# A change to a kernel

A Trainium2 kernel in raw Bass. Each change is traced through the code before it is run; then its result is given, and at the end why.

## The inputs

From the reference program:

~~~python
kernel_name = 'mk_cond_resid_d4_seqx_r8_71c83c'
~~~

The reference program's inputs, by name, type and shape:

~~~text
x: float32 [128, 32, 256]
itok_B_1_198: int32 [128]
itok_Bx257_0_4111: int32 [128, 257]
itok_B_37_3939: int32 [128]
itok_B_0_7: int32 [128]
itok_B_0_6: int32 [128]
L0_cond_weights: float32 [200, 32, 32]
L1_cond_Wq: float32 [256, 256]
L1_cond_Wk: float32 [128, 256]
L1_cond_Wv: float32 [128, 256]
L1_cond_Wo: float32 [256, 256]
L1_cond_q_norm_scale: float32 [32]
L1_cond_k_norm_scale: float32 [32]
L1_cond_k_blocks: float32 [4112, 4, 16, 32]
L1_cond_v_blocks: float32 [4112, 4, 16, 32]
L2_cond_weights: float32 [8, 32, 32]
L3_cond_W: float32 [256, 256]
L3_cond_A: float32 [8, 16, 256]
L3_cond_Bm: float32 [8, 256, 16]
L3_cond_scalings: float32 [8]
~~~

## The kernel

This version passes the check below. Parts that the changes do not touch are left out, as marked.

~~~python
import math
from contextlib import ExitStack
import concourse.bass as bass
from concourse import mybir
def cond_resid_kernel(
    nc, x, cond, table, kvlen, subj, adapt, w0, wq, wk, wv, wo, qscale, kscale, k_blocks, v_blocks, w2, w3, a3, b3, s3, out
):
    f32, bf16, i32 = mybir.dt.float32, mybir.dt.bfloat16, mybir.dt.int32
    ALU = mybir.AluOpType
    ACT = mybir.ActivationFunctionType
    AX = mybir.AxisListType
    B, C, T = x.shape
    NBLK = table.shape[1]
    POOL_BLOCKS, G, BLOCK, HD = k_blocks.shape
    H = wq.shape[0] // HD
    HPG = H // G
# ... lines 17 to 21 left out
    GB = 8
    ROWS = GB * W
    NG = B // GB
    TB = 128 // C
    NT = B // TB
    NS = (C + BLOCK - 2) // BLOCK + 1
    NW = NS * B
# ... lines 29 to 37 left out
    x_t = x.rearrange("(n b) c t -> n (b c) t", b=TB)
    out_t = out.rearrange("(n b) c t -> n (b c) t", b=TB)
# ... lines 40 to 42 left out
    v_d = nc.dram_tensor("values_by_group", [NG, BLOCK, ROWS, KVD], f32, kind="Internal").ap()
    x1_d = nc.dram_tensor("x1_spill", [NT, 128, T], f32, kind="Internal").ap()
    w0_d = nc.dram_tensor("w0_picked", [B, C * C], f32, kind="Internal").ap()
    w2_d = nc.dram_tensor("w2_picked", [B, C * C], f32, kind="Internal").ap()
    new_d = nc.dram_tensor("written_blocks", [NW * BLOCK, 2 * KVD], f32, kind="Internal").ap()
    new_blocks = new_d.rearrange("(n o) c -> n (o c)", o=BLOCK)
    new_rows = new_d.rearrange("(s b o) c -> s b (o c)", b=B, o=BLOCK)
    ctx = ExitStack()
    with ctx:
# ... lines 52 to 72 left out
        wpick = [room[:, pick_at:pick_at + C * C], proom[:, 0:C * C]]
# ... lines 74 to 81 left out
        oT = [eroom[:, T * i:T * i + T].rearrange("p (h f t) -> p h f t", h=HPG, f=TB) for i in (6, 7)]
# ... lines 83 to 87 left out
        ident = sb("ident", [128, 128])
# ... lines 89 to 96 left out
        in_tile = sb("in_tile", [128, TB])
        of_tile = sb("of_tile", [128, NT])
        in_group = sb("in_group", [128, GB])
        of_group = sb("of_group", [128, NG])
# ... lines 101 to 129 left out
        tok = sb("tok", [128, 4, C])
# ... lines 131 to 141 left out
        rd_idx = sb("rd_idx", [128, 2, NG + 1], i32)
        adiag = sb("adiag", [128, 128])
        amask = sb("amask", [128, B])
# ... lines 145 to 154 left out
        bd = sb("bd", [128, NT, 128])
# ... lines 156 to 162 left out
        qT = [sb(f"qT{i}", [128, GB, HPG, C]) for i in range(2)]
# ... lines 164 to 167 left out
        rrep = sb("rrep", [128, 2, G * HD])
        norm = [sb(f"norm{i}", [128, TB * HPG * C]) for i in range(2)]
# ... lines 170 to 191 left out
        ps_t, ps_o, ps_m = ps[4], ps[5], [ps[6], ps[7]]
        NORM_AT = TB * HPG * C
# ... lines 194 to 197 left out
        s_pickw = [sem("w0_picked_out"), sem("w2_picked_out")]
        s_bd0 = [sem(f"bd0_part{i}_in") for i in range(4)]
        s_bd2, s_bdz = sem("bd2_in"), sem("bd_zeroed")
# ... lines 201 to 221 left out
        s_order = [sem(f"old_reordered{i}") for i in range(2)]
# ... lines 223 to 227 left out
            sem(n) for n in ("l0_done", "x1T_copied", "x1_turned", "kvq_projected", "kv_copied", "q_copied", "x1_copied"))
        s_kr, s_ms, s_rstd, s_rope = (sem(n) for n in ("k_roped", "ms_ready", "rstd_ready", "rope_op"))
        s_qk, s_max, s_exp, s_rec, s_rrep, s_pt, s_ptc, s_pv = (
            sem(n) for n in ("qk_done", "max_done", "exp_done", "rec_done", "rec_spread", "p_turned", "pT_copied", "pv_done"))
        s_nt, s_ntc = sem("norm_turned"), sem("norm_copied")
        s_oc, s_pen1, s_pen, s_qrd = (sem(n) for n in ("oT_copied", "pen_distance", "pen_ready", "q_roped"))
        s_full = [sem(f"misc_full{i}") for i in range(2)]
        s_empty = [sem(f"misc_empty{i}") for i in range(2)]
        def load_bd(queue, part):
            tiles = slice(part * NT // 4, part * NT // 4 + NT // 4)
            by_tile = w0_d.rearrange("(n f) (c d) -> f c n d", f=TB, d=C)
            for f in range(TB):
                queue.dma_start(bd[C * f:C * f + C, tiles, C * f:C * f + C], by_tile[f, :, tiles, :]).then_inc(s_bd0[part], 16)
        block = ctx.enter_context(nc.Block())
# ... lines 242 to 249 stand in the diff
        BANK = {"x4": 0, "qT": 0, "x3": 1, "x2": 1, "xa": 1, "k0": 0, "k1": 0, "k2": 0, "k3": 0}
        def fin_step(k):
            kind, lag = FIN[k % 4]
            n = (k - lag) // 4
# ... lines 254 to 267 stand in the diff
        place = {}
        served = [0, 0]
        for k in range(-8, LAST + 1):
            for step in fin_step(k) + prep_steps(k):
                bank = int(step[0][1]) % 2 if step in FIRST_KEYS else BANK[step[0]]
                place[step] = (bank, served[bank])
                served[bank] += 1
        PER_LOOP = [16, 12]
        LOOPS = B // 16 - 2
        EARLY = 4
        ROPE = 6
        def rope_of_tile(tile):
            return tile - 2
        def misc(step, it):
            bank, before = place[step]
            return bank, before + PER_LOOP[bank] * it
        def await_bank(eng, step, it):
            bank, before = misc(step, it)
            if not isinstance(before, int) or before > 0:
                eng.wait_ge(s_empty[bank], before)
        def await_step(eng, step, it):
            bank, before = misc(step, it)
            eng.wait_ge(s_full[bank], before + 1)
        def await_copied(eng, step, it):
            bank, before = misc(step, it)
            eng.wait_ge(s_empty[bank], before + 1)
        def await_keys(eng, grp, it):
            last = {place[(f"k{i}", grp)][0]: (f"k{i}", grp) for i in range(4)}
            for step in last.values():
                await_copied(eng, step, it)
        def reordered_piece(i, which, piece):
            at = slice(4 * piece, 4 * piece + 4)
            return (new[i][0:ROWS, at, which, :].rearrange("p o (g d) -> p g o d", g=G),
                    old[i][0:ROWS, which, :].rearrange("p (g o d) -> p g o d", g=G, o=BLOCK)[:, :, at, :])
        def pieces_in_slot(k, by_slot):
            if k in (2, 3):
                return 0, (2 * (k - 2), 2 * (k - 2) + 1)
            kk = k + EARLY
            if k < 4 or kk // 8 + 2 >= NG:
                return 0, ()
            return kk // 8 % 2, by_slot.get(k % 8, ())
        def await_refill(eng, k, it, values):
            kk = max(k, 0) + EARLY
            i, fills = kk // 8 % 2, it + kk // 16 + 1
            eng.wait_ge(s_gold[i], 32 * fills + 32)
            if values:
                eng.wait_ge(s_vst[i], 16 * fills)
            else:
                await_keys(eng, kk // 8, it)
# ... lines 317 to 325 left out
        def _(dve):
# ... lines 327 to 342 left out
            put(v.tensor_scalar(part_m[:, 1:2], part_i[:, :], TB - 1, None, ALU.bitwise_and))
# ... lines 344 to 355 left out
            put(v.tensor_scalar(in_tile[:, :], iota[:, 0:TB], part[:, 1:2], None, ALU.is_equal))
            put(v.tensor_scalar(of_tile[:, :], iota[:, 0:NT], part[:, 2:3], None, ALU.is_equal))
            put(v.tensor_scalar(in_group[:, :], iota[:, 0:GB], part[:, 3:4], None, ALU.is_equal))
            put(v.tensor_scalar(of_group[:, :], iota[:, 0:NG], part[:, 4:5], None, ALU.is_equal))
# ... lines 360 to 376 left out
            for s in range(NS):
                put(v.tensor_scalar(diag[:, s, :], ident[:, :], blk[:, s:s + 1], None, ALU.mult))
# ... lines 379 to 382 left out
            put(v.tensor_scalar(tok[:, 2, :], iota[:, 0:C], cf[:, 4:5], None, ALU.add))
            put(v.tensor_scalar(tok[:, 3, :], iota[:, 0:C], cf[:, 5:6], None, ALU.add))
            settled()
            for i in (1, 2):
                for f in range(TB):
                    put(v.tensor_scalar(spread[:, i, C * f:C * f + C], tok[:, i + 1, :], in_tile[:, f:f + 1], None, ALU.mult))
            mark["positions"] = done[0]
            dve.wait_ge(s_pick[0], 16)
            put(v.tensor_scalar(wpick[0][:, ::C + 1], wpick[0][:, ::C + 1], 1.0, None, ALU.add))
            mark["w0"] = done[0]
            for s in range(NS):
                put(v.tensor_scalar(vtmp[:, s, :], iota[:, BLOCK * s:BLOCK * s + BLOCK], cf[:, 1:2], None, ALU.subtract))
                put(v.tensor_scalar(number[:, s:s + 1], part[:, 0:1], float(B * s + 1), None, ALU.add))
# ... lines 396 to 399 left out
            put(v.tensor_scalar(vlow[:, :, :], vtmp[:, :, :], float(C), None, ALU.is_lt))
# ... lines 401 to 446 left out
            for s in range(NS):
                put(v.tensor_scalar(diag[:, s, :], ident[:, :], owner[:, s:s + 1], None, ALU.mult))
# ... lines 449 to 467 left out
            for i, bit in enumerate((3, 2, 1, 0)):
                width -= 2 ** bit
                at = tok[:, 0, 0:C] if bit == 0 else moved[:, i % 2, 0:width]
                width = C if bit == 0 else width
                put(v.tensor_tensor(step_up[:, 0:width], src[:, 2 ** bit:2 ** bit + width], src[:, 0:width], ALU.subtract))
                settled()
                put(v.scalar_tensor_tensor(at, step_up[:, 0:width], off_bits[:, bit:bit + 1], src[:, 0:width], ALU.mult, ALU.add))
                settled()
                src = at
            for f in range(TB):
                put(v.tensor_scalar(spread[:, 0, C * f:C * f + C], tok[:, 0, :], in_tile[:, f:f + 1], None, ALU.mult))
# ... lines 479 to 497 left out
            def rotate(src, cos_t, sin_t, index, i, parts=(0, 1)):
# ... lines 499 to 506 left out
                first = ROPE * index
                if 0 in parts:
                    v.tensor_tensor(shaped(rp[:, 0, :]), src, src, ALU.mult).then_inc(s_rope, 1)
                    dve.wait_ge(s_rope, first + 1)
                    v.tensor_reduce(rms[:, i, 0, :], rp[:, 0, :].rearrange("p (h d) -> p h d", d=HD), AX.X, ALU.add).then_inc(s_rope, 1)
                    dve.wait_ge(s_rope, first + 2)
                    v.tensor_scalar(rms[:, i, 1, :], rms[:, i, 0, :], 1.0 / HD, EPS, ALU.mult, ALU.add).then_inc(s_ms, 1)
                    v.tensor_tensor(shaped(rp[:, 1, :]), src, over_heads(cos_t, 0, HD), ALU.mult).then_inc(s_rope, 1)
                if 1 in parts:
                    v.tensor_tensor(cut(shaped(rp[:, 2, :]), 0, HALF), cut(src, HALF, HD), over_heads(sin_t, 0, HALF), ALU.mult).then_inc(s_rope, 1)
                    v.tensor_tensor(cut(shaped(rp[:, 2, :]), HALF, HD), cut(src, 0, HALF), over_heads(sin_t, HALF, HD), ALU.mult).then_inc(s_rope, 1)
                    dve.wait_ge(s_rope, first + 5)
# ... lines 519 to 525 left out
            def first_pieces(i):
                dve.wait_ge(s_gold[i], 32)
                dve.wait_ge(s_qp, 1 + QUERIES.index((23, NT - 1)[i]))
                for piece in range(4):
                    v.tensor_copy(*reordered_piece(i, 0, piece)).then_inc(s_order[i], 1)
# ... lines 531 to 552 left out
            def rope_step(cur, prev, lookup=None):
                if cur is not None:
# ... lines 555 to 565 left out
                if prev is not None:
# ... lines 567 to 569 left out
                if cur is not None:
# ... lines 571 to 573 left out
                if prev is not None:
                    kwait(inverse)
                    once = kop(v.tensor_tensor(kn[:, i, 4, :], kn[:, i, 1, :], kn[:, i, 3, :], ALU.mult))
                if cur is not None:
                    kop(v.tensor_tensor(shaped(rp[:, 2, :])[:, :, :, 0:HALF], src[:, :, :, HALF:HD], over_heads(sin_t, 0, HALF), ALU.mult))
                elif lookup is not None:
                    look_up_block(lookup)
                if prev is not None:
                    kwait(once)
                    twice = kop(v.tensor_tensor(kn[:, i, 5, :], kn[:, i, 4, :], kn[:, i, 3, :], ALU.mult))
                if cur is not None:
                    rotated = kop(v.tensor_tensor(shaped(rp[:, 2, :])[:, :, :, HALF:HD], src[:, :, :, 0:HALF], over_heads(sin_t, HALF, HD), ALU.mult))
                if prev is not None:
                    kwait(twice)
                    better = kop(v.scalar_tensor_tensor(kn[:, i, 6, :], kn[:, i, 5, :], -3.0, kn[:, i, 3, :], ALU.add, ALU.mult))
                if cur is not None and lookup is not None:
                    look_up_block(lookup)
                if cur is not None:
# ... lines 592 to 595 left out
                if prev is not None:
# ... lines 597 to 607 left out
                if lookup is not None:
                    look_up_owner(lookup)
            def rotate_queries(it, n, parts):
                at = 4 * it + n
                rotate(qs[n % 2][:, :].rearrange("p (g h d) -> p g h d", g=G, d=HD),
                       ctab[:, 0, bass.ds(at, 1), :], stab[:, 0, bass.ds(at, 1), :], rope_of_tile(at), n % 2, parts)
            def scale_queries(it, n):
                scale_by_rstd(qr[n % 2][:, :].rearrange("p (h g d) -> p g h d", g=G, d=HD), s_qrd, rope_of_tile(4 * it + n), n % 2)
            def look_up_reads():
# ... lines 617 to 629 left out
                put(v.tensor_scalar(adiag[:, :], ident[:, :], cf[:, 2:3], None, ALU.mult))
                mark["reads"] = done[0]
            def reads_out():
                dve.wait_ge(s_reads, 1)
                put(v.tensor_copy(rd_idx[0:ROWS, :, 0:NG], ps[7][0:ROWS, 0:2 * NG].rearrange("p (j n) -> p j n", j=2)))
                put(v.tensor_copy(rd_idx[0:ROWS, 0, NG:NG + 1], ps[7][0:ROWS, NG - 1:NG]))
                mark["second"] = done[0]
                dve.wait_ge(s_scal, 16)
                put(v.tensor_scalar(amask[:, :], ps[7][:, 128:128 + B], part[:, 5:6], scal_col[:, :], ALU.is_equal, ALU.mult))
                mark["amask"] = done[0]
            for p in range(NT // 2):
# ... lines 641 to 645 left out
                if p == 2:
                    dve.wait_ge(s_pick[1], 16)
                    put(v.tensor_scalar(wpick[1][:, ::C + 1], wpick[1][:, ::C + 1], 1.0, None, ALU.add))
# ... lines 649 to 660 left out
            settled()
            band(0)
            first_pieces(0)
            dve.wait_ge(s_zfill, 16)
            rope_step(NT // 2, None)
            rope_step(NT // 2 + 1, NT // 2)
            rope_step(None, NT // 2 + 1)
            kwait(kops[0])
            first_pieces(1)
            def copy_keys(it, k):
                for kind, n in prep_steps(k):
                    bank, _ = misc((kind, n), it)
                    if kind in ("k0", "k1", "k2", "k3"):
                        await_step(dve, (kind, n), it)
# ... lines 675 to 680 stand in the diff
                    dve.wait_ge(s_qk, 8 * it + k // 2 + 1)
                    for half in range(2):
                        v.tensor_reduce(nmax[:, k // 2 % 2, 2 * half:2 * half + 2], ps_u[half][:, :, 0:KEYS], AX.X, ALU.max,
                                        negate=True).then_inc(s_max, 1)
                if k % 2 == 0 and 0 <= k // 2 - 1 < B // 2:
                    j = k // 2 - 1
                    dve.wait_ge(s_exp, b)
                    v.reciprocal(rrec[:, j % 2, :], rsum[:, j % 2, :]).then_inc(s_rec, 1)
                    dve.wait_ge(s_rec, 8 * it + j + 1)
                    if j >= 2:
                        dve.wait_ge(s_nt, 8 * it + j - 1)
                    v.tensor_copy(rrep[:, j % 2, :].rearrange("p (g d) -> p g d", g=G),
                                  rrec[:, j % 2, :].unsqueeze(2).broadcast_to([128, G, HD])).then_inc(s_rrep, 1)
                if k % 4 == 2 and 0 <= (k - 6) // 4 < NT:
                    n = (k - 6) // 4
                    dve.wait_ge(s_ntc, 4 * it + n + 1)
                    dve.wait_ge(s_pv, 8 * it + 2 * n + 2)
# ... lines 698 to 710 stand in the diff
                    rotate_queries(it, n, (1,))
                for n in rope_tiles(k, 0):
                    if k < 4:
                        dve.wait_ge(s_qc, QUERIES.index(n) + 1)
                    else:
                        dve.wait_ge(s_q[n % 2], 16 * (2 * it + n // 2) - 16)
                    rotate_queries(it, n, (0,))
                if k < 0:
# ... lines 719 to 729 stand in the diff
                        dve.wait_ge(s_x1[n % 4], 16 * (it + n // 4) + 16)
                        await_step(dve, (kind, n), it)
                        v.tensor_tensor(x2s[n % 2][:, :], ps_m[bank][:, 0:T], xin[n % 4][:, :], ALU.add).then_inc(s_empty[bank], 1)
                    if kind == "xa":
                        await_step(dve, (kind, n), it)
                        v.tensor_tensor(xam[n % 2][:, :].rearrange("p (f t) -> p f t", f=TB),
                                        ps_m[bank][:, 0:128].rearrange("p (f t) -> p f t", f=TB),
                                        amask[:, bass.ds(16 * it + 4 * n, TB)].unsqueeze(2).broadcast_to([128, TB, C]),
# ... lines 738 to 743 stand in the diff
            made = [0]
            def make(ins):
                made[0] += 1
                ins.then_inc(s_cchain, 1)
            def settled():
                pool.wait_ge(s_cchain, made[0])
            make(pool.memset(zcol[:, :], 0.0))
            make(pool.memset(ident[:, :], 0.0))
            make(pool.iota(iota_i[:, :], pattern=[[1, NW]], base=0, channel_multiplier=0))
            make(pool.iota(part_i[:, :], pattern=[[0, 1]], base=0, channel_multiplier=1))
            settled()
            make(pool.affine_select(out=ident[:, :], in_=ident[:, :], compare_op=ALU.not_equal, fill=1.0, base=0,
                                    pattern=[[-1, 128]], channel_multiplier=1))
            assert made[0] == cmark_iota
# ... lines 758 to 778 left out
            sel_v = mask_sel[:, :, :].rearrange("p s (f h t) -> p (s f) h t", h=HPG, t=C)
            make(pool.affine_select(out=sel_v, in_=sel_v, compare_op=ALU.not_equal, fill=NEG, base=0,
                                    pattern=[[-C, TB], [0, HPG], [-1, C]], channel_multiplier=1))
            assert made[0] == cmark_all
            pool.wait_ge(s_dset, mark["base"])
            for i in range(2):
                if i == 1:
                    pick_weights(1, s_subj, subj_i, w2)
                    pool.wait_ge(s_pickw[0], 16)
# ... lines 788 to 795 left out
            for r in range(2):
                at = wnat[:, 12 + 3 * r, :]
                pool.tensor_tensor(out=at, in0=at, in1=ident[:, :], op=ALU.add).then_inc(s_w3i, 1)
# ... lines 799 to 828 left out
            def gather_new(i, g2, reordered):
                stage_index(i, 1, g2)
                pool.wait_ge(s_gix[1], g2 - 1)
                pool.wait_ge(s_order[i], reordered)
# ... lines 833 to 854 left out
            for i in range(2):
                pool.wait_ge(s_order[i], 8)
# ... lines 857 to 860 left out
            def slot(it, k):
                b = 16 * it + k
                for n in rope_tiles(k, 0):
# ... lines 864 to 872 left out
                i, j, grp = (kk // 8) % 2, kk % 8, kk // 8 + 2
                if j == 4 and k > 0 and grp < NG:
                    fills = it + kk // 16 + 1
                    pool.wait_ge(s_gnew[i], 16 * fills)
                    gather_new(i, 2 * it + grp, 8 * fills + 8)
                if k % 8 == 5 and k >= 0 and k // 8 + 4 < NG:
# ... lines 879 to 881 left out
        def _(sp):
            column = "(b u) -> b u"
            sp.dma_start(kvlen_i[:, :], kvlen.rearrange(column, u=1)).then_inc(s_len, 16)
            sp.dma_start(cond_i[:, :], cond.rearrange(column, u=1)).then_inc(s_cond, 16)
            sp.dma_start(table_i[:, :], table).then_inc(s_tab, 16)
            sp.dma_start(subj_i[:, :], subj.rearrange(column, u=1)).then_inc(s_subj, 16)
            for u in range(4):
                sp.dma_start(xin[u][:, :], x_t[u, :, :]).then_inc(s_xin[u], 16)
            sp.wait_ge(s_dset, mark["w0"])
            sp.dma_start(w0_d, wpick[0][:, :]).then_inc(s_pickw[0], 16)
            sp.wait_ge(s_bdz, 1)
            sp.wait_ge(s_pickw[0], 16)
            load_bd(sp, 0)
            def past_waits():
                sp.sem_inc(s_sp_passed, 1)
            for n in range(NT):
                u = n % 4
                if n + 4 < NT:
                    sp.wait_ge(s_l0, n + 1)
                    sp.dma_start(xin[u][:, :], x_t[n + 4, :, :]).then_inc(s_xin[u], 16)
                sp.wait_ge(s_x1c, n + 1)
                sp.dma_start(x1_d[n, :, :], x1s[u][:, :]).then_inc(s_spill[u], 16)
                if n == 5:
                    for c in range(2):
                        sp.dma_start(wnat[:, 18 + c, :].rearrange("p (a r) -> p a r", a=NA),
                                     b3[:, 128 * c:128 * c + 128, :].rearrange("a o r -> o a r")).then_inc(s_ab, 16)
                if n == 12:
                    sp.wait_ge(s_dset, mark["w1"])
                    sp.dma_start(w2_d, wpick[1][:, :]).then_inc(s_pickw[1], 16)
            def store_values(i, g):
                sp.dma_start(v_d[g, :, :, :].rearrange("o r d -> r o d"), new[i][0:ROWS, :, 1, :]).then_inc(s_vst[i], 16)
            def load_values(i, g):
                by_key = v_d[g, :, :, :].rearrange("o (w f) d -> (o w) (f d)", f=GB)
                for c in range(2):
                    sp.dma_start(vg[i][:, c, :, :].rearrange("p f d -> p (f d)"), by_key[HK * c:HK * c + HK, :]).then_inc(s_vin[i], 16)
            for u in range(2):
                sp.sem_inc(s_out[u], 16)
            for i, n in enumerate(QUERIES):
# ... lines 920 to 925 stand in the diff
            sp.wait_ge(s_vst[0], 16)
            load_values(0, 0)
            for u in range(SPILLS):
                sp.wait_ge(s_qsp[u], 16 * len(spilled[u::SPILLS]))
            for u in range(4):
                sp.wait_ge(s_spill[u], 16 * (NT // 4))
            for u in range(4):
# ... lines 933 to 939 stand in the diff
                        sp.dma_start(qs[n % 2][:, :], q_d[4 * it + n + 2, :, :]).then_inc(s_q[n % 2], 16)
                if k in (5, 11) or k > 11 and k % 8 == 3 and grp < NG:
                    sp.wait_ge(s_vst[grp % 2], 16 * (it + grp // 2) + 16)
                    if grp >= 2:
                        past_waits()
                        sp.wait_ge(s_pv, 8 * it + GB // 2 * (grp - 1))
                    past_waits()
                    load_values(grp % 2, 2 * it + grp)
                for kind, n in fin_step(k):
                    if kind == "x2" and n + 4 < NT:
                        await_copied(sp, (kind, n), it)
                        sp.dma_start(xin[n % 4][:, :], x1_d[4 * it + n + 4, :, :]).then_inc(s_x1[n % 4], 16)
                    if kind == "x4":
                        await_copied(sp, (kind, n), it)
                        sp.dma_start(out_t[4 * it + n, :, :], x4s[n % 2][:, :]).then_inc(s_out[n % 2], 16)
                if k % 8 == 5 and k > 0 and k // 8 + 2 < NG:
                    grp = k // 8 + 2
                    sp.wait_ge(s_gnew[grp % 2], 16 * (it + grp // 2) + 16)
                    past_waits()
                    store_values(grp % 2, 2 * it + grp)
            run_slots(sp, slot)
            for u in range(2):
                sp.wait_ge(s_out[u], 16 * (NT // 2) + 16)
        @block.scalar
        def _(act):
# ... lines 965 to 967 left out
            a.activation(bd[:, :, :].rearrange("p n d -> p (n d)"), zcol[:, :].broadcast_to([128, NT * 128]), ACT.Copy).then_inc(s_bdz, 1)
# ... lines 969 to 974 left out
            for at, w, s_w in ((4, wq, s_wq), (8, wo, s_wo), (12, w3, s_w3)):
                for r in range(2):
                    rows = w[128 * r:128 * r + 128, :]
                    act.dma_start(wnat[:, at + 2 * r:at + 2 * r + 2, :], rows.rearrange(halves, c=2)).then_inc(s_w, 16)
            act.dma_start(wnat[:, 16:18, :], a3.rearrange("a r (c d) -> (a r) c d", c=2)).then_inc(s_ab, 16)
            def copy_weights(i, dst, src):
                act.wait_ge(s_wt, i + 1)
                a.activation(dst[:, :, :].rearrange("p c o -> p (c o)"), src[:, :], ACT.Copy).then_inc(s_wtc, 1)
# ... lines 983 to 985 left out
            act.wait_ge(s_pickw[0], 16)
# ... lines 987 to 994 left out
            a.activation(trig[:, 0, :, :], trig[:, 0, :, :], ACT.Copy, scale=-2.0, bias=1.0).then_inc(s_trig, 1)
            def permute_base(i, j):
                act.wait_ge(s_bg[2 * i + j], 16)
                a.activation(new[i][:, :, j, :].rearrange("p o (g d) -> p g o d", g=G),
                             old[i][:, j, :].rearrange("p (g o d) -> p g o d", g=G, o=BLOCK), ACT.Copy).then_inc(s_perm, 1)
# ... lines 1000 to 1002 left out
            def copy_x1T(n):
# ... lines 1004 to 1006 left out
                a.activation(x1T_tile(n).rearrange("p c t -> p (c t)"), ps[n % 2][:, 0:T], ACT.Copy).then_inc(s_xtc, 1)
            def copy_kv_x1(n):
# ... lines 1009 to 1013 left out
                a.activation(kv_tile(n), ps[4 + n % 2][:, 0:2 * KVD], ACT.Copy).then_inc(s_kvc, 1)
                if n >= 4:
                    act.wait_ge(s_spill[n % 4], 16 * (n // 4))
                a.activation(x1s[n % 4][:, :], ps[2 + n % 2][:, 0:T], ACT.Copy).then_inc(s_x1c, 1)
# ... lines 1018 to 1029 left out
            def regroup_wo():
                act.wait_ge(s_wo, 32)
                act.wait_ge(s_wt, 1)
                for r in range(2):
                    a.activation(wnat[:, 2 * r:2 * r + 2, :].rearrange("p h (g d) -> p h g d", g=G),
                                 wnat[:, 8 + 2 * r:10 + 2 * r, :].rearrange("p b c -> p (b c)").rearrange("p (g h d) -> p h g d", g=G, h=HPG),
                                 ACT.Copy).then_inc(s_woh, 1)
            LATE_WEIGHTS = {8: (2, woT, ps[7]), 10: (3, w3T, ps[6]), 12: (4, abT, ps[7])}
            a.activation(qr[1][:, :], zcol[:, :].broadcast_to([128, T]), ACT.Copy).then_inc(s_zero, 1)
# ... lines 1039 to 1043 left out
            for n in range(NT):
                if n + 1 < NT:
                    copy_x1T(n + 1)
                copy_kv_x1(n)
                if n % 2 == 1:
                    square_keys(n // 2)
                elif n > 0:
                    root(n // 2 - 1)
                if n == 5:
                    regroup_wo()
                if n in LATE_WEIGHTS:
                    copy_weights(*LATE_WEIGHTS[n])
            root(NT // 2 - 1)
            def first_pieces(i):
# ... lines 1058 to 1064 stand in the diff
                    act.wait_ge(s_qsp[spilled.index(n) % SPILLS], 16 * (spilled.index(n) // SPILLS))
                if n >= 4 and 8 <= spilled.index(n) < SPILLS:
                    act.wait_ge(s_spill[spilled.index(n) - 8], 16 * (NT // 4))
                a.activation(q1_tile(n), ps[i % 2][:, 0:T], ACT.Copy).then_inc(s_qc, 1)
                if i == 0:
                    act.wait_ge(s_dset, mark["second"])
                a.activation(pens[:, i, :], keypos[:, :], ACT.Square, bias=tok_off[:, i:i + 1]).then_inc(s_pen1, 1)
                if n == 1:
                    root(NT // 2)
                if n < 2:
                    act.wait_ge(s_qc, i + 1)
                    squares(NT // 2 + n, q1s[n].rearrange("p (g h d) -> p g h d", g=G, d=HD))
# ... lines 1077 to 1091 stand in the diff
                        act.wait_ge(s_rec, 8 * it + k // 2 - 1)
                        act.wait_ge(s_pt, 16 * it + k - 2)
                    act.wait_ge(s_max, 16 * it + k + half + 1)
                    for i in range(2):
                        g = 2 * half + i
                        last = a.activation(pex[:, k // 2 % 2, g, :], ps_u[half][:, i, 0:KEYS], ACT.Exp,
                                            bias=nmax[:, k // 2 % 2, g:g + 1], accum_out=rsum[:, k // 2 % 2, g:g + 1])
                    last.then_inc(s_exp, 1)
            def copy_turned(it, k, half):
                if 0 <= k // 2 - 1 < B // 2:
                    if half == 0 and k >= 4:
                        act.wait_ge(s_pv, 8 * it + k // 2 - 1)
                    act.wait_ge(s_pt, 16 * it + k - 1 + half)
                    a.activation(pT[:, 2 * half:2 * half + 2, :, :].rearrange("p g c r -> p (g c r)"), ps_t[0:HK, :],
# ... lines 1106 to 1117 stand in the diff
                    copy_turned(it, k, 0)
                    exponentials(it, k, 1)
                for kind, n in fin_step(k - 1):
                    bank, _ = misc((kind, n), it)
                    if kind == "x4":
                        if k >= 11:
# ... lines 1124 to 1135 stand in the diff
                    if kind == "qT":
                        await_step(act, (kind, n), it)
# ... lines 1138 to 1143 stand in the diff
            mm, turn_over = nc.tensor.matmul, nc.tensor.transpose
            def turn_weights(i, bank):
                o = bank[:, :].rearrange("p (c o) -> p c o", c=2)
                for c in range(2):
                    for r in range(2):
                        dst = o[:, c, 128 * r:128 * r + 128]
                        if i == 0:
                            src = wnat[:, 2 * r + c, :]
                        elif i == 2:
                            src = wnat[:, 2 * r + c, :]
                        elif i == 4:
                            src = wnat[:, 16 + 2 * c + r, :]
                        else:
                            src = wnat[:, 4 * i + 2 * r + c, :]
                        last = turn_over(dst, src, ident[:, :])
# ... lines 1159 to 1161 left out
            def relay(rows, bank):
                for at, i in enumerate(rows):
                    last = mm(bank[:, NT * at:NT * at + NT], spread[:, i, :], of_tile[:, :], start=True, stop=True)
# ... lines 1165 to 1184 left out
            def first_stage(n):
                if n % 8 == 0:
                    pe.wait_ge(s_bd0[n // 8], 16 * TB)
# ... lines 1188 to 1190 left out
                for c in range(2):
                    last = mm(ps[n % 2][:, 128 * c:128 * c + 128], xin[n % 4][:, 128 * c:128 * c + 128], bd[:, n, :],
                              start=True, stop=True)
                last.then_inc(s_l0, 1)
            def project(n):
# ... lines 1196 to 1200 left out
                for c in range(2):
                    last = turn_over(ps[2 + n % 2][:, 128 * c:128 * c + 128], xT[:, c, :], ident[:, :])
# ... lines 1203 to 1207 left out
            for n in range(NT):
# ... lines 1209 to 1225 left out
                if n == 29:
                    pe.wait_ge(s_wtc, 5)
                    pe.wait_ge(s_dset, mark["reads"])
                    for j in range(2):
                        mm(ps[7][0:ROWS, NG * j:NG * j + NG], gspread[:, j, :, :].rearrange("p w f -> p (w f)"), of_group[:, :],
                           start=True, stop=True)
                    mm(ps[7][:, 128:128 + B], ones[:, :], adiag[:, :], start=True, stop=True).then_inc(s_reads, 1)
# ... lines 1233 to 1245 left out
            def misc_step(it, kind, n):
                bank, _ = misc((kind, n), it)
                m = ps_m[bank]
                if kind == "qT":
                    pe.wait_ge(s_qrd, 4 * it + n + 1)
                    await_bank(pe, (kind, n), it)
                    for h in range(HPG):
                        last = turn_over(m[:, 128 * h:128 * h + 128],
                                         qr[n % 2][:, 128 * h:128 * h + 128], ident[:, :])
                if kind[0] == "k":
                    i, o0 = n % 2, 4 * int(kind[1])
                    if kind == "k0":
                        pe.wait_ge(s_gnew[i], 16 * (it + n // 2) + 16)
                    await_bank(pe, (kind, n), it)
                    for o in range(4):
                        last = turn_over(m[:, ROWS * o:ROWS * o + ROWS], new[i][0:ROWS, o0 + o, 0, :], ident[0:ROWS, 0:ROWS])
                if kind == "x2":
                    pe.wait_ge(s_oc, 4 * it + n + 1)
                    await_bank(pe, (kind, n), it)
                    for h in range(HPG):
                        last = mm(m[:, 0:T], oT[n % 2][:, h, :, :].rearrange("p f t -> p (f t)"), woT[:, h, :],
                                  start=(h == 0), stop=(h == HPG - 1))
                if kind == "x3":
                    if n == 0:
                        pe.wait_ge(s_bd2, 16 * TB)
                    await_copied(pe, ("x2", n), it)
                    await_bank(pe, (kind, n), it)
                    for c in range(2):
                        last = mm(m[:, 128 * c:128 * c + 128], x2s[n % 2][:, 128 * c:128 * c + 128],
                                  bd[:, bass.ds(4 * it + n, 1), :].rearrange("p a b -> p (a b)"), start=True, stop=True)
                if kind == "xa":
                    await_copied(pe, ("x3", n), it)
                    await_bank(pe, (kind, n), it)
                    for c in range(2):
                        last = mm(m[:, 0:128], abT[:, 0, 128 * c:128 * c + 128], x3T[n % 2][:, c, :], start=(c == 0), stop=(c == 1))
                if kind == "x4":
                    await_copied(pe, ("xa", n), it)
                    await_bank(pe, (kind, n), it)
                    for c in range(2):
                        mm(m[:, 0:T], x3T[n % 2][:, c, :], w3T[:, c, :], start=(c == 0), stop=False)
                    last = mm(m[:, 0:T], xam[n % 2][:, :], abT[:, 1, :], start=False, stop=True)
                last.then_inc(s_full[bank], 1)
            def turn_half(it, k, half):
                pe.wait_ge(s_exp, 16 * it + k - 1 + half)
                if k >= 4 or half == 1:
                    pe.wait_ge(s_ptc, 16 * it + k - 2 + half)
                for i in range(2):
                    for c in range(2):
                        at = 128 * (2 * i + c)
                        last = turn_over(ps_t[0:HK, at:at + 128], pex[:, (k // 2 - 1) % 2, 2 * half + i, HK * c:HK * c + HK], ident[:, :])
                last.then_inc(s_pt, 1)
            def penalties(it, k, half):
                if k >= 2:
                    pe.wait_ge(s_exp, 16 * it + k - 1 + half)
# ... lines 1300 to 1305 stand in the diff
                    grp, f, n = k // 8, k % 8, k // 4
                    if k == 4:
                        pe.wait_ge(s_pen, 2)
                    if k % 4 == 0:
                        await_copied(pe, ("qT", n), it)
                    if f == 0:
                        await_keys(pe, grp, it)
                    if k == 0:
                        penalties(it, k, 0)
                    penalties(it, k, 1)
                    for f2 in range(2):
                        for g in range(G):
                            rows = slice(HD * g, HD * g + HD)
                            last = mm(ps_u[g // 2][HPG * C * f2:HPG * C * f2 + HPG * C, g % 2, 0:KEYS],
                                      qT[grp % 2][rows, f + f2, :, :].rearrange("p h t -> p (h t)"),
                                      kT[grp % 2][rows, f + f2, :, :].rearrange("p o w -> p (o w)"), start=False, stop=True)
                    last.then_inc(s_qk, 1)
                if k % 2 == 0 and 0 <= k - 4 < B:
                    kb = k - 4
                    pe.wait_ge(s_ptc, b - 2)
                    if kb % GB == 0:
                        pe.wait_ge(s_vin[kb // GB % 2], 32 * (it + kb // 16) + 32)
                    if kb % 4 == 0 and kb >= 4:
                        pe.wait_ge(s_oc, 4 * it + kb // 4)
                    if kb % 4 == 2:
                        pe.wait_ge(s_ntc, 4 * it + kb // 4 + 1)
                    for f2 in range(2):
                        f = kb % GB + f2
                        col = HPG * C * (f % TB)
                        for c in range(2):
                            for g in range(G):
                                last = mm(ps_o[HD * g:HD * g + HD, col:col + HPG * C], vg[kb // GB % 2][:, c, f, HD * g:HD * g + HD],
                                          pT[:, g, c, HPG * C * f2:HPG * C * f2 + HPG * C], start=(c == 0), stop=(c == 1))
# ... lines 1339 to 1353 stand in the diff
        "L1_cond_v_blocks", "L2_cond_weights", "L3_cond_W", "L3_cond_A", "L3_cond_Bm", "L3_cond_scalings"]
_OUTS = [((128, 32, 256), "float32")]
def kernel(**inputs):
    import numpy as _np
    import concourse.bacc as _bacc
    from concourse import mybir as _mybir
    from concourse.bass_utils import run_bass_kernel_spmd as _run
    nc = _bacc.Bacc("TRN2", target_bir_lowering=False, num_devices=1)
    arrays, args = {}, []
    for name in _INS:
        a = _np.ascontiguousarray(inputs[name])
        arrays[f"in_{name}_dram"] = a
        args.append(nc.dram_tensor(f"in_{name}_dram", a.shape, _mybir.dt.from_np(a.dtype), kind="ExternalInput").ap())
# ... lines 1367 to 1372 left out
~~~

## The check

Each version is built for the chip and then run in the instruction-level simulator with its race detector on. The run must end, and the outputs must be finite and agree with the reference within bounds. A version can fail by a data race, a semaphore race, a deadlock, NaN or inf, wrong values, a read of memory that it has not written, or a refusal by the build. The simulator fills memory that was never written with NaN and refuses most reads of bytes that still belong to an earlier tile.

## Change 1, to the kernel above

~~~diff
--- before.py
+++ after.py
@@ -242,8 +242,8 @@
         mark = {}
         cmark_iota, cmark_ones, cmark_masks = 5, 6, 9
         cmark_all = cmark_masks + 4 + HALF
-        PREP = {0: [("k0", None)], 1: [("k1", None)], 3: [("qT", 0)], 4: [("k2", None)], 5: [("k3", None)], 7: [("qT", 1)]}
-        FIRST_PREP = {0: [("qT", 0)], 1: [("qT", 1)], 2: [("k0", None)], 3: [("k1", None)], 4: [("k2", None)],
+        PREP = {0: [("k0", None)], 1: [("qT", -1), ("k1", None)], 4: [("k2", None)], 5: [("qT", 0), ("k3", None)]}
+        FIRST_PREP = {0: [("qT", 0)], 2: [("k0", None)], 3: [("k1", None)], 4: [("k2", None)],
                       5: [("k3", None)]}
         FIN = {3: ("x2", 7), 0: ("x3", 8), 1: ("xa", 9), 2: ("x4", 10)}
         LAST = 4 * (NT - 1) + 11
@@ -254,14 +254,13 @@
             return [(kind, n)] if 0 <= n < NT else []
         def prep_steps(k):
             grp, table = k // 8 + 1, PREP if k >= 0 else FIRST_PREP
-            if not 0 <= grp < NG:
-                return []
-            return [(kind, grp if u is None else 2 * grp + u) for kind, u in table.get(k % 8, [])]
+            steps = [(kind, grp if u is None else 2 * grp + u) for kind, u in table.get(k % 8, [])]
+            return [(kind, n) for kind, n in steps if 0 <= n < (NT if kind == "qT" else NG)]
         def rope_slots(n):
             first = 8 * (n // 2 - 1)
             if n == 2:
                 return first, first + 1, first + 2
-            return (first + 2, first + 3, first + 4) if n % 2 else (first - 2, first, first + 1)
+            return (first + 2, first + 3, first + 4) if n % 2 else (first - 2, first, first + 3)
         def rope_tiles(k, stage):
             return [n for n in range(2, NT) if rope_slots(n)[stage] == k]
         FIRST_KEYS = [(f"k{i}", 0) for i in range(4)]
@@ -675,6 +674,12 @@
                         o = 4 * int(kind[1])
                         v.tensor_copy(kT[n % 2][:, :, o:o + 4, :].rearrange("p f o w -> p o f w"),
                                       ps_m[bank][:, 0:4 * ROWS].rearrange("p (o w f) -> p o f w", o=4, w=W)).then_inc(s_empty[bank], 1)
+            def key_pieces(it, k):
+                i, pieces = pieces_in_slot(k, {5: (0,), 6: (1,), 7: (2, 3)})
+                for piece in pieces:
+                    if piece == 0:
+                        await_refill(dve, k, it, False)
+                    v.tensor_copy(*reordered_piece(i, 0, piece)).then_inc(s_order[i], 1)
             def slot(it, k):
                 b = 16 * it + k
                 if k % 2 == 0 and 0 <= k < B:
@@ -698,13 +703,13 @@
                     v.tensor_tensor(oT[n % 2][:, :, :, :].rearrange("p h f t -> p f h t"),
                                     ps_o[:, 0:NORM_AT].rearrange("p (f h t) -> p f h t", f=TB, h=HPG),
                                     norm[n % 2][:, :].rearrange("p (f h t) -> p f h t", f=TB, h=HPG), ALU.mult).then_inc(s_oc, 1)
+                if k % 2 == 0 and k >= 0:
+                    copy_keys(it, k)
                 for kind, n in fin_step(k):
                     bank, _ = misc((kind, n), it)
                     if kind == "x3":
                         await_step(dve, (kind, n), it)
                         v.tensor_copy(x3T[n % 2][:, :, :].rearrange("p c t -> p (c t)"), ps_m[bank][:, 0:T]).then_inc(s_empty[bank], 1)
-                if k % 2 == 0 and k >= 0:
-                    copy_keys(it, k)
                 for n in rope_tiles(k, 2):
                     scale_queries(it, n)
                 for n in rope_tiles(k, 1):
@@ -719,11 +724,8 @@
                     copy_keys(it, k)
                 if k == 1:
                     band(1)
-                i, pieces = pieces_in_slot(k, {6: (0, 1), 7: (2, 3)})
-                for piece in pieces:
-                    if piece == 0:
-                        await_refill(dve, k, it, False)
-                    v.tensor_copy(*reordered_piece(i, 0, piece)).then_inc(s_order[i], 1)
+                if k % 8 != 5:
+                    key_pieces(it, k)
                 for kind, n in fin_step(k):
                     bank, _ = misc((kind, n), it)
                     if kind == "x2":
@@ -738,6 +740,8 @@
                                         ALU.mult).then_inc(s_empty[bank], 1)
                 if k % 2 == 1 and k > 0:
                     copy_keys(it, k)
+                if k % 8 == 5:
+                    key_pieces(it, k)
             run_slots(dve, slot)
         @block.gpsimd
         def _(pool):
@@ -920,6 +924,11 @@
                 if n >= 4:
                     sp.wait_ge(s_qc, i + 1)
                     sp.dma_start(q_d[n, :, :], q1_tile(n)).then_inc(s_qsp[spilled.index(n) % SPILLS], 16)
+                if n == 11:
+                    sp.wait_ge(s_pickw[1], 16)
+                    by_tile = w2_d.rearrange("(n f) (c d) -> f c n d", f=TB, d=C)
+                    for f in range(TB):
+                        sp.dma_start(bd[C * f:C * f + C, :, C * f:C * f + C], by_tile[f]).then_inc(s_bd2, 16)
             for i in range(2):
                 sp.wait_ge(s_gnew[i], 16)
                 store_values(i, i)
@@ -933,7 +942,7 @@
                 sp.dma_start(xin[u][:, :], x1_d[u, :, :]).then_inc(s_x1[u], 16)
             def slot(it, k):
                 grp = k // 8 + 1
-                for n in rope_tiles(k, 2):
+                for n in rope_tiles(k, 1):
                     if n + 2 < NT:
                         sp.wait_ge(s_rope, ROPE * rope_of_tile(4 * it + n) + ROPE)
                         past_waits()
@@ -1058,7 +1067,6 @@
                 act.wait_ge(s_gold[i], 32)
                 for piece in range(4):
                     a.activation(*reordered_piece(i, 1, piece), ACT.Copy).then_inc(s_order[i], 1)
-            by_tile = w2_d.rearrange("(n f) (c d) -> f c n d", f=TB, d=C)
             for i, n in enumerate(QUERIES):
                 act.wait_ge(s_qp, i + 1)
                 if n >= 4 and spilled.index(n) >= SPILLS:
@@ -1077,15 +1085,11 @@
                 if n == 24:
                     root(NT // 2 + 1)
                     a.activation(exp_of_zero[:, :], zcol[:, :], ACT.Exp)
-                if n == 11:
-                    act.wait_ge(s_pickw[1], 16)
-                    for f in range(TB):
-                        act.dma_start(bd[C * f:C * f + C, :, C * f:C * f + C], by_tile[f]).then_inc(s_bd2, 16)
                 if n == 0:
                     first_pieces(0)
                 if n == NT - 1:
                     first_pieces(1)
-            V_PIECES = {4: (0,), 5: (1,), 6: (2,), 7: (3,)}
+            V_PIECES = {5: (0, 1), 7: (2, 3)}
             def exponentials(it, k, half):
                 if 0 <= k < B:
                     if half == 0 and k >= 4:
@@ -1106,12 +1110,6 @@
                                  ACT.Copy).then_inc(s_ptc, 1)
             def slot(it, k):
                 b = 16 * it + k
-                if k % 4 == 2 and 0 <= (k - 6) // 4 < NT:
-                    n = (k - 6) // 4
-                    act.wait_ge(s_nt, 8 * it + 2 * n + 2)
-                    if n >= 2:
-                        act.wait_ge(s_oc, 4 * it + n - 1)
-                    a.activation(norm[n % 2][:, :], ps_o[:, NORM_AT:2 * NORM_AT], ACT.Copy).then_inc(s_ntc, 1)
                 i, pieces = pieces_in_slot(k, V_PIECES)
                 if k % 2 == 0:
                     exponentials(it, k, 0)
@@ -1124,12 +1122,6 @@
                             act.wait_ge(s_out[n % 2], 16 * (2 * it + n // 2) + 16)
                         await_step(act, (kind, n), it)
                         a.activation(x4s[n % 2][:, :], ps_m[bank][:, 0:T], ACT.Copy).then_inc(s_empty[bank], 1)
-                if k % 2 == 1:
-                    copy_turned(it, k - 1, 1)
-                for piece in pieces:
-                    if piece == 0:
-                        await_refill(act, k, it, True)
-                    a.activation(*reordered_piece(i, 1, piece), ACT.Copy).then_inc(s_order[i], 1)
                 for kind, n in prep_steps(k):
                     bank, _ = misc((kind, n), it)
                     m = ps_m[bank]
@@ -1138,6 +1130,18 @@
                         a.activation(qT[n // 2 % 2][:, TB * (n % 2):TB * (n % 2) + TB, :, :],
                                      m[:, 0:HPG * 128].rearrange("p (h f t) -> p f h t", h=HPG, f=TB),
                                      ACT.Copy, scale=SCALE).then_inc(s_empty[bank], 1)
+                if k % 2 == 1:
+                    copy_turned(it, k - 1, 1)
+                if k % 4 == 1 and 0 <= (k - 5) // 4 < NT:
+                    n = (k - 5) // 4
+                    act.wait_ge(s_nt, 8 * it + 2 * n + 2)
+                    if n >= 2:
+                        act.wait_ge(s_oc, 4 * it + n - 1)
+                    a.activation(norm[n % 2][:, :], ps_o[:, NORM_AT:2 * NORM_AT], ACT.Copy).then_inc(s_ntc, 1)
+                for piece in pieces:
+                    if piece == 0:
+                        await_refill(act, k, it, True)
+                    a.activation(*reordered_piece(i, 1, piece), ACT.Copy).then_inc(s_order[i], 1)
             run_slots(act, slot)
         @block.tensor
         def _(pe):
@@ -1300,6 +1304,12 @@
                 for i in range(2):
                     mm(ps_u[half][:, i, 0:KEYS], mask_sel[:, k // 2 % 2, :],
                        pens[:, bass.ds(4 * it + k // 4, 1), :].rearrange("p a k -> p (a k)"), start=True, stop=False)
+            def turn_norm(it, k):
+                if 0 <= k // 2 - 1 < B // 2:
+                    j = k // 2 - 1
+                    pe.wait_ge(s_rrep, 8 * it + j + 1)
+                    at = NORM_AT + 128 * (j % 2)
+                    turn_over(ps_o[:, at:at + 128], rrep[:, j % 2, :], ident[:, :]).then_inc(s_nt, 1)
             def slot(it, k):
                 b = 16 * it + k
                 if k % 2 == 0 and 0 <= k < B:
@@ -1339,15 +1349,18 @@
                     last.then_inc(s_pv, 1)
                 if k % 2 == 1 and 0 < k < B - 1:
                     penalties(it, k + 1, 0)
+                queries = [step for step in prep_steps(k) if step[0] == "qT"]
+                keys = [step for step in prep_steps(k) if step[0] != "qT"]
+                for kind, n in queries:
+                    misc_step(it, kind, n)
                 if 0 <= k // 2 - 1 < B // 2:
                     turn_half(it, k - k % 2, k % 2)
-                for kind, n in fin_step(k) + prep_steps(k):
+                if k % 4 == 1:
+                    turn_norm(it, k)
+                for kind, n in keys + fin_step(k) if k % 2 == 0 else fin_step(k) + keys:
                     misc_step(it, kind, n)
-                if k % 2 == 1 and 0 <= k // 2 - 1 < B // 2:
-                    j = k // 2 - 1
-                    pe.wait_ge(s_rrep, 8 * it + j + 1)
-                    at = NORM_AT + 128 * (j % 2)
-                    turn_over(ps_o[:, at:at + 128], rrep[:, j % 2, :], ident[:, :]).then_inc(s_nt, 1)
+                if k % 4 == 3:
+                    turn_norm(it, k)
             run_slots(pe, slot)
 _INS = ["x", "itok_B_1_198", "itok_Bx257_0_4111", "itok_B_37_3939", "itok_B_0_7", "itok_B_0_6", "L0_cond_weights", "L1_cond_Wq",
         "L1_cond_Wk", "L1_cond_Wv", "L1_cond_Wo", "L1_cond_q_norm_scale", "L1_cond_k_norm_scale", "L1_cond_k_blocks",
~~~

### Trace

**1. Hunks, in order.**
- PREP/FIRST_PREP: qT moves to k%8 = 1 and 5. Bank 0, `place`.
- `prep_steps`: the bound is now per kind.
- `rope_slots`: stage 2 of even n moves from first+1 to first+3.
- DVE: `key_pieces` uses slots 5, 6, 7 and runs last at k%8 = 5. `copy_keys` precedes x3 on even k.
- SP: takes the w2 load into `bd` (s_bd2). The `qs` reload goes from stage 2 to stage 1.
- ACT: loses the w2 load. V_PIECES becomes {5: (0,1), 7: (2,3)}. The norm copy moves from k%4 = 2 to k%4 = 1, and the qT copy precedes `copy_turned`.
- PE: queries first; `turn_norm` comes early at k%4 = 1 and last at k%4 = 3; keys go before fin on even k.

**2. Constants.** B=128, C=32, T=256, so TB=4, NT=32, NG=16, LAST=135. HPG·C=64 from `128 = HPG*C*2`, so NORM_AT=256.

**3. qT numbering.** k=1 gives grp 1, u=-1, n=1. k=5 gives n=2, k=9 gives 3, k=121 gives grp 16, n=31. k=125 would give 32 and is filtered. k=-8 gives n=0. Each n appears once, at k=4n-3, ahead of its use at k=4n under `await_copied(pe, ("qT", n), it)`. Per 16 slots, bank 0 serves 4 x4, 4 qT and 8 keys, which is 16; bank 1 serves 12. PER_LOOP still holds.

**4. Does PE issue order match `place`?** Bank 0 takes x4 only at k%4=2, where PREP is empty. At k=1 and 5, `place` has qT then key, and PE issues `queries` then `keys`. x3 and xa are in bank 1, so swapping keys and fin changes no bank's order. DVE copies k0 then x3, and xa then k1, as PE fills them.

**5. Are qT halves overwritten while read?** n=1 writes half 1 of `qT[0]` at ACT slot 1 while k=0 and 2 read half 0. n=5 writes half 1 at slot 17, whose reads ended at k=6; its s_full comes from later PE work. No overlap.

**6. qr reuse.** PE turns n=3 at slot 9. Scaling n=5 rewrites `qr[1]` at DVE slot 12, after `dve.wait_ge(s_qk, ...)` for k=12, later on PE than slot 9. n=1: turn at 1, rewrite at 4, behind s_qk of k=4. n=2: turn at 5, rewrite by n=4 at 11, behind s_qk of k=10. Matmuls complete in program order in the Trainium skill's TensorE page, so these waits cover the reads.

**7. Rope overlap.** n=4 now has stages 6, 8, 11; n=5 has 10, 11, 12. Part 0 of n=5 writes `rp[:, 0]` and `rp[:, 1]` before n=4 is scaled. Could that destroy n=4's sum? At k=11 scaling precedes part 1, so `rp[:, 2]` or a separate sum buffer survives; slots 0 and 1 would not. The destination of the sum and the body of `scale_by_rstd` are left out. `rms[:, i]` alternates with n%2, and n=6 comes at 14. This remains an unseen risk, not a finding.

**8. qs reload.** SP slot 8 waits `s_rope >= ROPE*2+6` for n=4. Part 1 reads `src` in increments 4 and 5, both below 6. Part 0 reads came earlier. Then n=6 is loaded, and DVE slot 14 waits s_q for it. Order of reloads is still 2, 3, 4, 5. The definition of `s_sp_passed` is left out.

**9. Norm turn and bank 5.** At slot 5, PE issues qT2, turn_half, then turn j=1 behind s_rrep 2 from DVE slot 4. ACT slot 5 waits `s_nt` 2, then reads `ps_o[:, 256:512]`. The next PE write there is pv kb=2 in slot 6, which waits s_ntc 1. DVE's oT also waits s_ntc 1.
Question: does turn j=2 in slot 7 hit the bank while DVE reads oT n=0? s_rrep 3 comes before oT in DVE slot 6, so it does not protect. At k%4=3 the turn stays after fin, and x2 n=0 waits `s_oc` 1 first. Slot 9's turn follows pv kb=4, which also waits s_oc 1. The bank's users stay ordered.
The pv groups are issued without a turn between their c=0 and c=1, so no turn clears an open sum's bits.
Last: ACT k=129 gives n=31, and PE k=129 gives j=63, the final turn.

**10. Piece refills.** k=5: kk=9, i=1, grp 1. `await_refill` needs k3 of group 1 copied, and that copy is in DVE slot 5. An early placement would wait for ever; the `k % 8 == 5` branch follows `copy_keys(it, k)`. DVE gives 1+1+2 pieces and ACT 2+2, so s_order rises by 8 per fill, all before the gather at pool k=8. ACT at k=13 wants s_vst[0] ≥ 32, supplied by SP's store at k=5. Piece 0 still leads on both engines.

**11. Deadlock at slot 13.** PE: qT4 (scaled DVE 11), turn_half, turn_norm (rrep from DVE 12), xa, k3. k3 needs ACT's qT copy, which ACT now reaches before `copy_turned`. ACT's `copy_turned` needs turn_half, issued before k3. DVE slot 12 needs k2, which needs x4 of slot 10 copied in ACT 11. No cycle.

**12. w2 on SP.** `n == 11` follows `sp.wait_ge(s_qc, i + 1)`; ACT's copy waited `s_qp`, after PE's first-stage reads of `bd`. `s_pickw[1]` is raised by a store SP issued at n=12 of its earlier loop, so it is waitable. Four DMAs still give 64, matching x3's wait `16 * TB`. `by_tile` is defined locally on SP.

**13. First use of bank 1.** qT1 no longer writes before k1 at k=-5 on `ps[7]`. DVE's `amask` read is among the puts covered by `settled()` ahead of the final rope_steps. qT0 at k=-8 waits s_qrd 1, still ahead of k1; the increment's exact line inside `rope_step` is left out.

**14. Weighing.** Printed counts, bank order and buffer lifetimes close. The riskiest printed access is the norm turn against oT in bank 5, closed by x2's `pe.wait_ge(s_oc, 4 * it + n + 1)` before the turn at k%4=3. The remaining doubt is the unseen home of the rope sum in step 7; failure there would be wrong values. The forecast is a pass.

Verdict before the run: it passes the check (chance of passing: 77 in 100).

### Result

The version passed the check.

## Why change 1 passed

A near version failed with a data race:

~~~text
PsumBankConflict: PSUM bank conflict (core 0): Activation READ(bank5) and the earlier PE WRITE(bank5) both use PSUM bank 5, partitions 0-31, and nothing orders them: the earlier instruction is PE instruction #414 and engine Activation is only synchronized with PE instructions through #403.
Prior Instruction I-3990 :  PE Matmult wait:S[pT_copied]>=4 out=[dt.float32@bank5_set+128:[[512, 32], [1, 64]]] in=[dt.float32@pT_room_set:[[1024, 88], [1, 64]], dt.float32@blocks_room_set+3072:[[5632, 88], [1, 32]]] start_tensor_calc=True stop_tensor_calc=False tile_size=(128, 32) tile_position=(0, 0) 
[cut]
~~~

From that version to this one (the hunks that bear on the fault; one other is left out):

~~~diff
--- before.py
+++ after.py
@@ -1111,10 +1111,4 @@
             def slot(it, k):
                 b = 16 * it + k
-                if k % 4 == 2 and 0 <= (k - 6) // 4 < NT:
-                    n = (k - 6) // 4
-                    act.wait_ge(s_nt, 8 * it + 2 * n + 2)
-                    if n >= 2:
-                        act.wait_ge(s_oc, 4 * it + n - 1)
-                    a.activation(norm[n % 2][:, :], ps_o[:, NORM_AT:2 * NORM_AT], ACT.Copy).then_inc(s_ntc, 1)
                 i, pieces = pieces_in_slot(k, V_PIECES)
                 if k % 2 == 0:
@@ -1139,4 +1133,10 @@
                 if k % 2 == 1:
                     copy_turned(it, k - 1, 1)
+                if k % 4 == 1 and 0 <= (k - 5) // 4 < NT:
+                    n = (k - 5) // 4
+                    act.wait_ge(s_nt, 8 * it + 2 * n + 2)
+                    if n >= 2:
+                        act.wait_ge(s_oc, 4 * it + n - 1)
+                    a.activation(norm[n % 2][:, :], ps_o[:, NORM_AT:2 * NORM_AT], ACT.Copy).then_inc(s_ntc, 1)
                 for piece in pieces:
                     if piece == 0:
@@ -1332,4 +1338,6 @@
                     if kb % 4 == 0 and kb >= 4:
                         pe.wait_ge(s_oc, 4 * it + kb // 4)
+                    if kb % 4 == 2:
+                        pe.wait_ge(s_ntc, 4 * it + kb // 4 + 1)
                     for f2 in range(2):
                         f = kb % GB + f2
@@ -1348,13 +1356,10 @@
                 if 0 <= k // 2 - 1 < B // 2:
                     turn_half(it, k - k % 2, k % 2)
+                if k % 4 == 1:
+                    turn_norm(it, k)
                 for kind, n in keys + fin_step(k) if k % 2 == 0 else fin_step(k) + keys:
                     misc_step(it, kind, n)
-                if k % 2 == 1 and 0 <= k // 2 - 1 < B // 2:
-                    j = k // 2 - 1
-                    pe.wait_ge(s_rrep, 8 * it + j + 1)
-                    if j % 2 == 0 and j >= 2:
-                        pe.wait_ge(s_ntc, 4 * it + j // 2)
-                    at = NORM_AT + 128 * (j % 2)
-                    turn_over(ps_o[:, at:at + 128], rrep[:, j % 2, :], ident[:, :]).then_inc(s_nt, 1)
+                if k % 4 == 3:
+                    turn_norm(it, k)
             run_slots(pe, slot)
 _INS = ["x", "itok_B_1_198", "itok_Bx257_0_4111", "itok_B_37_3939", "itok_B_0_7", "itok_B_0_6", "L0_cond_weights", "L1_cond_Wq",
~~~

The easiest break is in PSUM bank 5, between ACT's norm copy from `ps_o[:, NORM_AT:2 * NORM_AT]` and PE's value matmuls into the same bank's lower columns. The copy waits `s_nt`, which orders it after the turns. That wait does not stop PE's next write. The line that does is `if kb % 4 == 2:` with `pe.wait_ge(s_ntc, 4 * it + kb // 4 + 1)`. It stands in the passing kernel and remains here.

The near version lacks this line. Its message names a PE matmul waiting `S[pT_copied]>=4`. From `pe.wait_ge(s_ptc, b - 2)` that gives b = 6, kb = 2. Output offset 128 is 64 times (f % TB) with f = 2. The unordered reader is likely the norm copy for n = 0, which the near version issues in slot 6.

In the near version PE waited `s_ntc` only before the turns of even j from 2 on; the one for n = 0 is j = 2, in slot 7, after that matmul. With the wait at kb = 2, PE program order also covers that later turn, so its own wait could go.

The rule comes from the message, and the Trainium skill's PSUM page agrees: two engines must not use one bank and quadrant together, even at different columns.

On a chip. No chip run of this version is shown, and a pass in the simulator leaves that open.

The trace in hindsight. The forecast was right. Step 9 decided it: pv kb=2 "waits s_ntc 1", which recounts correctly and is exactly the order the near version lacked. Step 14 ranked a different bank 5 pair as riskiest, the turn against oT; its closing wait on `s_oc` is also real.

Step 13 is false in "qT1 no longer writes before k1 at k=-5 on ps[7]": `BANK` gives qT bank 0, so qT1 never used `ps[7]`. What left k=-7 was a use of bank 0, `ps[6]`.

Step 3's "at k=4n-3" holds for n = 1 to 31; n = 0 is at -8, as that step also says. Step 1's "stage 2 of even n moves" leaves out n = 2, which `rope_slots` returns early and keeps at first+2.

Steps 7, 8 and 13 leaned on left-out lines. The pass settles, for the simulator, step 7's doubt about the rope sum.

To carry over. When a PSUM read moves among another engine's writes to the same bank and quadrant, check both directions: the reader's wait that covers the earlier write, and a wait that covers the reader's completion before the writer's very next access to that bank and quadrant, even at other columns.
